# A change to a kernel

A Trainium2 kernel in raw Bass. Each change is traced through the code before it is run; then its result is given, and at the end why.

## The inputs

The reference program's inputs, by name, type and shape:

~~~text
L0_attn_x: float32 [16, 512, 128]
L0_attn_qkv_w: float32 [128, 128]
L0_attn_temp: float32 [16, 1]
L0_attn_out_w: float32 [128, 128]
L0_attn_out_b: float32 [128]
L0_ffn_W1: float32 [4, 128, 512]
L0_ffn_b1: float32 [4, 512]
L0_ffn_W2: float32 [4, 512, 128]
L0_ffn_b2: float32 [4, 128]
L0_ffn_Wg: float32 [128, 4]
L0_ffn_bg: float32 [4]
L1_attn_w_qkv: float32 [128, 384]
L1_attn_w_proj: float32 [128, 128]
L1_attn_b_proj: float32 [128]
L1_ffn_expert_sel: float32 [32, 128]
L1_ffn_keys: float32 [32, 128, 64]
L1_ffn_values: float32 [32, 64, 128]
~~~

## The kernel

This version passes the check below. Parts that the changes do not touch are left out, as marked.

~~~python
from contextlib import ExitStack
import numpy as np
import concourse.bass as bass
from concourse import mybir
ALU = mybir.AluOpType
ACT = mybir.ActivationFunctionType
AXX = mybir.AxisListType.X
F32 = mybir.dt.float32
F32R = mybir.dt.float32r
BF16 = mybir.dt.bfloat16
FP16 = mybir.dt.float16
P = 128
D = 128
BATCH, SEQ = 16, 512
BLK = SEQ // P
TILES = BATCH
PAIRS = TILES // 2
HEADS, HD = 16, 8
E0, FF0 = 4, 512
FB0 = FF0 // P
E1, FF1 = 32, 64
FB1 = E1 * FF1 // P
PER1 = P // FF1
TOP1 = 4
LEAD = 4
RING1 = 8
BIG = 3.0e38
LN_EPS = 1e-5
GROUPS, HPG = 4, 4
# ... lines 30 to 36 stand in the diff
KIND = (0, 1, 0, 3, 4, 3)
HP = 2
def token_constants():
    c = {}
    c["ident"] = np.eye(P, dtype=np.float32)
    s = np.zeros((P, E0, P), np.float32)
    for e in range(E0):
        s[e, e, :] = 1
    c["sel_expert"] = s.reshape(P, -1)
    s = np.zeros((P, FB1, P), np.float32)
    for part in range(3):
        for e in range(E1):
            s[part * E1 + e, e // PER1, (e % PER1) * FF1:(e % PER1 + 1) * FF1] = 1
# ... lines 50 to 54 left out
    for j in range(HPG):
        small[32 * j + 3 * HD, 10] = 1
    for ch in range(P):
        small[ch, 16 + ch // HD] = 1
# ... lines 59 to 61 left out
    for ch in range(P):
        s[ch // HD, ch] = 1
    c["head_rows"] = s
    s = np.zeros((P, GROUPS, 4, P), np.float32)
    for g in range(GROUPS):
        for j in range(HPG):
            for d in range(HD):
                ch, r = (HPG * g + j) * HD + d, 32 * j + d
                s[ch, g, 0, r] = s[ch, g, 0, r + HD] = 1
                s[ch, g, 1, r + 2 * HD] = 1
                s[ch, g, 2, r] = s[ch, g, 2, r + 2 * HD] = 1
                s[ch, g, 3, r + HD] = 1
    c["stack"] = s.reshape(P, -1)
    theta = (np.float32(1.0) / np.float32(10000.0) ** (np.arange(0, HD, 2, dtype=np.float32) / np.float32(HD))
             * np.float32(3.0)).astype(np.float32)
    ang = (np.arange(SEQ, dtype=np.float32)[:, None] * theta[None, :]).astype(np.float32)
    cos, sin = np.cos(ang.astype(np.float64)), np.sin(ang.astype(np.float64))
    col = np.arange(SEQ)
    pos = BLK * (col % P) + col // P
    ch = np.arange(P) % HD
# ... lines 82 to 85 left out
def macaron(nc, x_in, w, const, out):
    whole = ExitStack()
    with whole:
        def sem(name):
            return whole.enter_context(nc.semaphore(name))
        def persistent(name, shape, dt=F32):
            return whole.enter_context(nc.sbuf_tensor(name, shape, dt))
        ps = whole.enter_context(nc.psum_tensor("ps", [P, 8, 512], F32))
# ... lines 94 to 103 left out
        xnT = persistent("xnT", [P, SEQ])
        xnT_hl = [persistent(f"xnT_hl{b}", [P, 2, SEQ], F32R) for b in range(2)]
# ... lines 106 to 110 left out
        def early_sb(name, shape, dt=F32):
            return early.enter_context(nc.sbuf_tensor(name, shape, dt))
# ... lines 113 to 126 left out
        onehotT = [early_sb(f"onehotT{b}", [P, SEQ], BF16) for b in range(2)]
# ... lines 128 to 130 left out
        temp_b = early_sb("temp_b", [P, HEADS])
        temp_ind = early_sb("temp_ind", [P, HEADS])
# ... lines 133 to 138 left out
        def ffn0_sb(name, shape, dt=F32):
            return ffn0_own.enter_context(nc.sbuf_tensor(name, shape, dt))
        x_masked = [ffn0_sb(f"x_masked{b}", [P, E0, 2, SEQ], F32R) for b in range(2)]
        g32 = ffn0_sb("g32", [P, FB0, SEQ])
        g_hi = ffn0_sb("g_hi", [P, FB0, SEQ], F32R)
        g_lo = ffn0_sb("g_lo", [P, FB0, SEQ], F32R)
        ffn0_own.close()
        att0_own = ExitStack()
        def att0_sb(name, shape, dt=F32):
            return att0_own.enter_context(nc.sbuf_tensor(name, shape, dt))
        w32 = [att0_sb(f"w32_{b}", [P, SEQ]) for b in range(4)]
        wsq = [att0_sb(f"wsq{b}", [P, SEQ]) for b in range(4)]
        norm2 = att0_sb("norm2", [P, 1])
        inv2 = att0_sb("inv2", [P, 1])
        norm_ind = att0_sb("norm_ind", [P, HEADS])
        smax = att0_sb("smax", [P, BLK])
        sexp = att0_sb("sexp", [P, BLK, HEADS])
        ssum = att0_sb("ssum", [P, BLK])
        pi = [att0_sb(f"pi{b}", [P, BLK, P]) for b in range(2)]
        piT = att0_sb("piT", [P, SEQ])
        pi_rows = att0_sb("pi_rows", [P, SEQ])
        pi_sum = att0_sb("pi_sum", [P, 1])
        prod = att0_sb("prod", [P, SEQ])
        dots = att0_sb("dots", [P, 4])
        outT = att0_sb("outT", [P, SEQ])
        att0_own.close()
        early.close()
        def ffn1_memory():
            with ExitStack() as own:
                def sb(name, shape, dt=F32):
                    return own.enter_context(nc.sbuf_tensor(name, shape, dt))
                m = dict(
# ... lines 171 to 174 left out
                    gateT=[sb(f"gateT{b}", [P, SEQ], BF16) for b in range(2)],
                    relu=sb("relu", [P, 4, SEQ]), m32=sb("m32", [P, RING1, SEQ]),
                    hi=sb("hi", [P, RING1, SEQ], F32R), lo=sb("lo", [P, RING1, SEQ], F32R),
                    yT=sb("yT", [P, SEQ]))
            return m
        ffn1_mem = ffn1_memory()
        late = ExitStack()
        def late_sb(name, shape, dt=F32):
            return late.enter_context(nc.sbuf_tensor(name, shape, dt))
        w_qk = late_sb("w_qk", [P, 4, 2, P], F32R)
        w_v = late_sb("w_v", [P, P])
        w_o = late_sb("w_o", [P, P])
        out_b1 = late_sb("out_b1", [P, D])
        stack_sel = late_sb("stack_sel", [P, GROUPS, 4, P], F32R)
        cos_t = late_sb("cos_t", [P, SEQ])
        sin_t = late_sb("sin_t", [P, SEQ])
# ... lines 191 to 200 stand in the diff
        prob = late_sb("prob", [P, HP, BLK, SEQ])
        prob_lo = late_sb("prob_lo", [P, HP, BLK, SEQ], FP16)
        v32 = late_sb("v32", [P, BLK, D])
        vrest = late_sb("vrest", [P, 2, BLK, D])
        v_parts = [late_sb(f"v_parts{b}", [P, BLK, HEADS, VC], BF16) for b in range(2)]
        o_sum = late_sb("o_sum", [P, HPG * BLK, HD])
        o_rcp = late_sb("o_rcp", [P, HPG * BLK])
        o_all = late_sb("o_all", [P, BLK, D])
        oT = late_sb("oT", [P, SEQ])
        late.close()
        x_first, x_rest, w_in, stage_free = sem("x_first"), sem("x_rest"), sem("w_in"), sem("stage_free")
        consts, setup = sem("consts"), sem("setup")
# ... lines 213 to 216 left out
        def sig(ph, name):
            ph = KIND[ph]
            if (ph, name) not in signals:
                signals[ph, name] = sem(f"{name}_{ph}")
            return signals[ph, name]
# ... lines 222 to 270 left out
        PASS1, PASS2, OB, MISC = 0, 2, 6, 7
        def prob_hi(s):
            return prob[:, s].bitcast(BF16).rearrange("p b (n two) -> p b n two", two=2)[:, :, :, 1]
        def wide(bank, rows=P, dt=F32):
            v = ps[0:rows, bank, :]
            return v if dt == F32 else v.bitcast(dt)
        def rows4(bank):
            return ps[:, bank, :].rearrange("p (b n) -> p b n", b=BLK)
# ... lines 279 to 326 left out
        def _(pool):
# ... lines 328 to 360 left out
            for ph in range(3):
                if ph == 1:
                    for b in range(2):
                        last = pool.memset(pi[b][:], 0.0)
                    last.then_inc(sig(1, "zeroed"), 1)
# ... lines 366 to 373 left out
            for ph in (3, 4, 5):
                if ph in FFN1_PH:
# ... lines 376 to 378 left out
                    last.then_inc(sig(ph, "zeroed"), 1)
                    over_tiles(pool, ph, *low_parts(ph, m))
                else:
                    def bias(t):
# ... lines 383 to 400 left out
                    def value_rest(t, p, i):
                        pool.wait_ge(sig(4, "v_part"), t * 2 + i + 1)
                        parts = v_parts[p][:, :, :, HD * i:HD * i + HD]
                        cur = v32 if i == 0 else vrest[:, 0]
                        pool.tensor_tensor(vrest[:, i].rearrange("p b (h d) -> p b h d", d=HD),
                                           cur[:].rearrange("p b (h d) -> p b h d", d=HD), parts,
                                           ALU.subtract).then_inc(sig(4, "v_rest"), 1)
                    def step4(t, p, h, more):
# ... lines 409 to 411 left out
                        if h == 3 and more:
                            bias(n)
                        if h in (6, 8) and more:
                            rope_sum(n, h // 8)
                        pool.wait_ge(sig(4, "prob"), t * 2 * HEADS + 2 * h + 2)
                        s, kb = h % HP, slice(BLK - POOL_KB, BLK)
                        pool.tensor_tensor(prob_lo[:, s, kb], prob[:, s, kb], prob_hi(s)[:, kb],
                                           ALU.subtract).then_inc(sig(4, "lo_pool"), 1)
                        if h == 4 and more:
                            x_low(n, q)
                        if h in (7, 8) and more:
                            rope_low(n, q, h - 7)
                        if h in (9, 12) and more:
# ... lines 425 to 431 stand in the diff
                        bias(t)
                        x_low(t, p)
# ... lines 434 to 440 stand in the diff
                            step4(t, p, h, True)
                    def body4(t, p, more):
                        for h in range(EARLY, HEADS):
                            step4(t, p, h, more)
                        if more:
                            for h in range(EARLY):
                                step4(t + 1, 1 - p, h, two_more(t))
                    over_tiles(pool, 4, head4, body4)
                barrier(pool, ph + 1)
        @block.scalar
        def _(act):
            def copy(o, i):
                return act.activation(o, i, ACT.Copy)
            def transposed(ph, t, p):
                act.wait_ge(sig(ph, "tr"), t + 1)
                copy(xnT[:], wide(TR)).then_inc(sig(ph, "xnT"), 1)
                copy(xnT_hl[p][:, 0, :], wide(TR)).then_inc(sig(ph, "x_hi"), 1)
            def ffn0(ph):
                def hot(t, p):
                    act.wait_ge(sig(ph, "hotT"), t + 1)
                    src = wide(SM, dt=BF16)[0:3 * E0, 512:1024]
# ... lines 462 to 467 left out
                def body(t, p, more):
                    for fb in range(FB0):
                        act.wait_ge(sig(ph, "h"), t * FB0 + fb + 1)
                        act.activation(g32[:, fb, :], wide(H0 + fb % 2), ACT.Gelu).then_inc(sig(ph, "gelu"), 1)
# ... lines 472 to 478 left out
            def ffn1(ph):
# ... lines 480 to 483 left out
                def gateT(t, p):
                    act.wait_ge(sig(ph, "gT"), t + 1)
                    copy(m["gateT"][p][0:3 * E1, :], wide(TR, dt=BF16)[0:3 * E1, 0:512])\
# ... lines 487 to 490 left out
                def y_out(t):
                    act.wait_ge(sig(ph, "y"), t + 1)
                    copy(m["yT"][:], wide(Y1)).then_inc(sig(ph, "yT"), 1)
                def step(t, p, fb, more, before=None):
                    act.wait_ge(sig(ph, "h"), t * FB1 + fb + 1)
                    act.activation(m["relu"][:, fb % 4, :], wide(h1_bank[fb]), ACT.Relu)\
# ... lines 497 to 499 left out
                    elif before is not None:
                        high(before, FB1 - 1)
# ... lines 502 to 507 left out
                def head(t, p):
                    transposed(ph, t, p)
                    sigmoid(t, p)
                    act.wait_ge(sig(ph, "zeroed"), 1 + FIRST[ph] // TILES)
# ... lines 512 to 514 left out
                def body(t, p, more):
                    for fb in range(LEAD, FB1):
                        step(t, p, fb, more)
                    if more:
                        for fb in range(LEAD):
                            if fb == LEAD - 1:
                                y_out(t)
                            step(t + 1, 1 - p, fb, True, before=t)
# ... lines 523 to 526 left out
            def attention0():
                ph = 1
                def step(t, k, here):
                    if here(0):
                        act.wait_ge(sig(ph, "piT"), t + 1)
                        copy(piT[:], wide(PT)).then_inc(sig(ph, "piT_sb"), 1)
# ... lines 533 to 537 left out
                    if here(0):
                        act.wait_ge(sig(ph, "pi_rows"), t + 1)
                        act.activation(pi_rows[:], wide(PR), ACT.Copy, accum_out=pi_sum[:])\
                           .then_inc(sig(ph, "pi_sum"), 1)
                    if here(2):
                        act.wait_ge(sig(ph, "w"), t + 3)
                        a = (k + 2) % 4
                        act.activation(wsq[a][:], wide(WT), ACT.Square, accum_out=norm2[:])\
                           .then_inc(sig(ph, "wsq"), 1)
                        copy(w32[a][:], wide(WT)).then_inc(sig(ph, "w32"), 1)
                three_deep(act, step)
            def attention1():
                ph = 4
                one_row = small[:, 10:11]
# ... lines 552 to 564 stand in the diff
                    copy(xnT_hl[p][:, 0, :], wide(MISC)).then_inc(sig(ph, "x_hi"), 1)
                def head_b(t, p):
                    act.wait_ge(sig(ph, "v"), t + 1)
                    copy(v32[:], rows4(MISC)).then_inc(sig(ph, "v32"), 1)
                    part(t, p, 0)
                def part(t, p, i):
                    if i > 0:
                        act.wait_ge(sig(ph, "v_rest"), 2 * t + i)
                    else:
                        act.wait_ge(sig(ph, "v32"), t + 1)
                    src = v32 if i == 0 else vrest[:, i - 1]
                    copy(v_parts[p][:, :, :, HD * i:HD * i + HD], src[:].rearrange("p b (h d) -> p b h d", d=HD))\
                        .then_inc(sig(ph, "v_part" if i < 2 else "v_parts"), 1)
                def rope_high(t, p, a):
                    act.wait_ge(sig(ph, "rope_sum"), t * 2 + a + 1)
                    copy(qk_hl[p][:, a, 0], rope[:, 2]).then_inc(sig(ph, "qk_hi"), 1)
                def exps(t, h):
                    s = h % HP
                    for half in range(2):
                        act.wait_ge(sig(ph, "st"), t * 2 * HEADS + 2 * h + half + 1)
                        b0 = PASS2 + 2 * half
                        act.activation(prob[:, s, 2 * half:2 * half + 2, :], ps[:, b0:b0 + 2, :], ACT.Exp,
                                       scale=SCALE).then_inc(sig(ph, "prob"), 1)
                def project(t):
                    act.wait_ge(sig(ph, "oT"), t + 1)
                    copy(oT[:], wide(MISC)).then_inc(sig(ph, "oT_sb"), 1)
                def step(t, p, h, more, before=None):
# ... lines 592 to 598 stand in the diff
                            project(before)
                    if h == 3:
                        queries(t, 1, q_sh[:, 1, :], "qsh")
# ... lines 602 to 608 stand in the diff
                        queries(t, 2, q_sh[:, 0, :], "qsh")
                    if h in (7, 8) and more:
                        rope_high(n, q, h - 7)
# ... lines 612 to 618 stand in the diff
                        queries(t, 3, q_sh[:, 1, :], "qsh")
# ... lines 620 to 626 stand in the diff
                        part(n, q, 2)
                    if h == 15 and more:
                        queries(n, 0, q_sh[:, 0, :], "qsh")
                def head(t, p):
                    head_a(t, p)
                    head_b(t, p)
                    for a in range(2):
# ... lines 634 to 643 stand in the diff
                        step(t, p, h, True)
                def body(t, p, more):
                    for h in range(EARLY, HEADS):
                        step(t, p, h, more)
                    if more:
                        for h in range(EARLY):
                            step(t + 1, 1 - p, h, two_more(t), before=t)
                    else:
                        project(t)
                over_tiles(act, ph, head, body)
            ffn0(0)
            barrier(act, 1)
# ... lines 656 to 666 left out
        def _(dve):
# ... lines 668 to 689 left out
            def normalise(ph, t, part):
# ... lines 691 to 700 left out
                else:
                    dve.wait_ge(sig(ph, "rstd"), t + 1)
                    for b in range(BLK):
                        last = dve.tensor_scalar(xn[:, b, :], x_block(ph, t, b),
                                                 meanvar[:, b, 0:1], rstd[:, b:b + 1],
                                                 ALU.subtract, ALU.mult)
# ... lines 707 to 710 left out
            def bias_parts():
# ... lines 712 to 720 left out
                for k in range(2):
                    once.step(dve.tensor_scalar(bias_r[:, 0, k], bias_p[:, 0, k], small[:, 3 * k:3 * k + 1],
                                                None, ALU.mult))
                    once.settle()
                    once.step(dve.scalar_tensor_tensor(out=bias_r[:, 1, k], in0=bias_p[:, 1, k],
                                                       scalar=small[:, 3 * k + 1:3 * k + 2],
                                                       in1=bias_r[:, 0, k], op0=ALU.mult, op1=ALU.add))
                    once.settle()
                    once.step(dve.scalar_tensor_tensor(out=bias_m[:, k], in0=bias_p[:, 2, k],
                                                       scalar=small[:, 3 * k + 2:3 * k + 3],
                                                       in1=bias_r[:, 1, k], op0=ALU.mult, op1=ALU.add))
# ... lines 732 to 734 left out
            def attention0_weights():
                dve.wait_ge(consts, 16 * 6)
                once.step(dve.tensor_tensor(temp_ind[:], temp_b[:], small[:, 16:16 + HEADS], ALU.mult))
# ... lines 738 to 741 left out
            def ffn0(ph):
                rc = Chain(dve, sig(ph, "route_steps"), 8)
                ac = Chain(dve, sig(ph, "add_steps"), BLK * E0)
                def route(t, p):
                    rc.tile(t)
                    dve.wait_ge(sig(ph, "lg"), t + 1)
                    lg = ps[:, SM, 0:BLK * E0].rearrange("p (b e) -> p b e", e=E0)
# ... lines 749 to 751 left out
                    rc.step(dve.tensor_reduce(best[:], logit[:], AXX, ALU.max))
# ... lines 753 to 756 left out
                    rc.step(dve.tensor_tensor(equal[:], equal[:], small[:, 6:10].unsqueeze(1).broadcast_to(bc),
                                              ALU.mult))
                    rc.settle()
                    rc.step(dve.tensor_reduce(first[:], equal[:], AXX, ALU.max))
# ... lines 761 to 764 left out
                    rc.step(dve.tensor_scalar(half_hot[p][:], logit[:], 0.5, None, ALU.mult))
# ... lines 766 to 770 left out
                def masked(t, p, e):
                    dve.wait_ge(sig(ph, "mask"), t * E0 + e + 1)
                    dve.tensor_tensor(x_masked[p][:, e], xnT_hl[p][:].bitcast(F32),
                                      wide(MASK + e % 2).unsqueeze(1).broadcast_to([P, 2, SEQ]),
                                      ALU.mult).then_inc(sig(ph, "x_masked"), 1)
# ... lines 776 to 778 left out
                def add_y(t, p, tb):
                    dve.wait_ge(sig(ph, "y"), t * BLK + tb + 1)
                    xt = x_block(ph, t, tb)
                    for e in range(E0):
                        last = dve.scalar_tensor_tensor(
                            out=xt, in0=ps[:, Y0 + tb % 2, e * D:e * D + D].unsqueeze(1),
                            scalar=half_hot[p][:, tb, e:e + 1],
                            in1=xt, op0=ALU.mult, op1=ALU.add)
# ... lines 787 to 835 left out
            def ffn1(ph):
                m = ffn1_mem
                rc = Chain(dve, sig(ph, "route_steps"), 11)
                def top(t, stage):
# ... lines 840 to 855 left out
                    if stage == 2:
# ... lines 857 to 860 left out
                        rc.step(dve.tensor_tensor(m["gate"][:], m["gate"][:], m["sig"][:], ALU.mult))
# ... lines 862 to 867 left out
                def gate_part(part):
                    rest = [m["gate"][:], m["rest"][:, 0], m["rest"][:, 1]]
                    to = m["parts"][:, :, E1 * part:E1 * part + E1]
                    rc.settle()
                    rc.step(copy(to, rest[part]))
                    if part < 2:
                        rc.settle()
                        rc.step(sub(rest[part + 1], rest[part], to))
# ... lines 876 to 880 left out
                def add_y(t):
                    dve.wait_ge(sig(ph, "y_rows"), t + 1)
                    dve.scalar_tensor_tensor(out=x_tile(ph, t), in0=rows4(TR), scalar=0.5, in1=x_tile(ph, t),
                                             op0=ALU.mult, op1=ALU.add).then_inc(sig(ph, "x_done"), 4)
                def step(t, p, fb, more, before=None):
# ... lines 886 to 888 left out
                    dve.tensor_tensor(m["m32"][:, fb % RING1], m["relu"][:, fb % 4], wide(G1 + fb % 2),
                                      ALU.mult).then_inc(sig(ph, "m"), 1)
                    if fb > 0:
                        low(t, fb - 1)
                    elif before is not None:
                        low(before, FB1 - 1)
# ... lines 895 to 906 left out
                def body(t, p, more):
                    for fb in range(LEAD, FB1):
                        step(t, p, fb, more)
                    if more:
                        for fb in range(LEAD):
                            step(t + 1, 1 - p, fb, True, before=t)
# ... lines 913 to 916 left out
            def attention0():
# ... lines 918 to 920 left out
                def scaled(t):
# ... lines 922 to 928 left out
                    hc.step(dve.tensor_scalar(norm_ind[:], temp_ind[:], inv2[:], None, ALU.mult))
                    hc.settle()
                    dve.sem_inc(sig(ph, "norm_ind"), 1)
                bc = [P, BLK, HEADS]
                def shifted(t):
                    dve.wait_ge(sig(ph, "s"), t + 1)
                    s = ps[:, SC, 0:BLK * HEADS].rearrange("p (b h) -> p b h", h=HEADS)
                    hc.step(dve.tensor_reduce(smax[:], s, AXX, ALU.max))
# ... lines 937 to 939 left out
                def softmax(t, p):
                    dve.wait_ge(sig(ph, "s_exp"), t + 1)
                    hc.step(dve.tensor_reduce(ssum[:], sexp[:], AXX, ALU.add))
# ... lines 943 to 945 left out
                    hc.step(dve.tensor_tensor(pi[p][:, :, 0:HEADS], sexp[:],
                                              ssum[:].unsqueeze(2).broadcast_to(bc), ALU.mult))
                    hc.settle()
                    dve.sem_inc(sig(ph, "pi"), 1)
                def minus_attn(t, k):
# ... lines 951 to 953 left out
                    bc_.step(dve.tensor_tensor_reduce(out=prod[:], in0=wsq[k][:], in1=pi_rows[:], scale=1.0,
                                                      scalar=0.0, op0=ALU.mult, op1=ALU.add,
                                                      accum_out=dots[:, 0:1]))
                    bc_.step(dve.tensor_scalar(dots[:, 1:2], pi_sum[:], 1e-8, -1.0, ALU.add, ALU.mult))
# ... lines 958 to 960 left out
                    bc_.step(dve.tensor_scalar(dots[:, 3:4], dots[:, 0:1], dots[:, 2:3], -1.0,
                                               ALU.mult, ALU.add))
# ... lines 963 to 965 left out
                def attended(t, k):
                    dve.wait_ge(sig(ph, "w32"), t + 1)
                    dve.scalar_tensor_tensor(out=outT[:], in0=w32[k][:], scalar=dots[:, 0:1], in1=pi_rows[:],
                                             op0=ALU.mult, op1=ALU.mult).then_inc(sig(ph, "outT"), 1)
# ... lines 970 to 1002 left out
                once.step(sub(w_qk[:, :, 1], qk_stage, w_qk[:, :, 0].bitcast(F32)))
                once.step(copy(ident_r[:], ident[:]))
                once.settle()
                dve.sem_inc(sig(4, "weights"), 1)
            def attention1():
                ph = 4
                def rotary(t, i):
                    dve.wait_ge(sig(ph, "qk"), t * 4 + i + 1)
                    if i == 2:
                        dve.wait_ge(sig(ph, "rope_sum"), t * 2 + 1)
                    dve.tensor_tensor(rope[:, i % 2], wide(MISC), (cos_t, sin_t)[i % 2][:],
                                      ALU.mult).then_inc(sig(ph, "qk_read"), 1)
# ... lines 1015 to 1027 stand in the diff
                    sub(prob_lo[:, s, kb], prob[:, s, kb], prob_hi(s)[:, kb]).then_inc(sig(ph, "lo_dve"), 1)
                def output(t, g):
                    dve.wait_ge(sig(ph, "pv"), (t * GROUPS + g + 1) * HPG)
                    o = ps[:, OB, 0:HPG * BLK * VC].rearrange("p (n c) -> p n c", c=VC)
                    dve.tensor_reduce(o_sum[:], o[:, :, 0:3 * HD].rearrange("p n (k d) -> p n d k", k=3),
                                      AXX, ALU.add)
                    dve.reciprocal(o_rcp[:], o[:, :, 3 * HD]).then_inc(sig(ph, "o_read"), 1)
                    dve.wait_ge(sig(ph, "o_read"), t * GROUPS + g + 1)
                    to = o_all[:].rearrange("p b (h d) -> p h b d", d=HD)[:, HPG * g:HPG * g + HPG]
                    src = o_sum[:].rearrange("p (j b) d -> p j b d", j=HPG)
                    rcp = o_rcp[:].rearrange("p (j b) -> p j b", j=HPG)
                    last = dve.tensor_tensor(to, src, rcp.unsqueeze(3).broadcast_to([P, HPG, BLK, HD]), ALU.mult)
                    if g == GROUPS - 1:
                        last.then_inc(sig(ph, "o_all"), 1)
                def head(t, p):
                    normalise(ph, t, 0)
                    normalise(ph, t, 1)
# ... lines 1045 to 1054 stand in the diff
                    dve.wait_ge(sig(ph, "y"), t + 1)
                    dve.wait_ge(sig(ph, "biased"), t + 1)
                    dve.tensor_tensor(x_tile(ph, t), x_tile(ph, t), rows4(MISC), ALU.add)\
                       .then_inc(sig(ph, "x_done"), 4)
                def step(t, p, h, more, before=None):
                    n = t + 1
                    if h == 1 and more:
                        normalise(ph, n, 0)
                    if h == 2 and more:
                        normalise(ph, n, 1)
                    ahead = h + AHEAD
                    if ahead < HEADS or more:
                        maxima(t + ahead // HEADS, ahead % HEADS // HPG, ahead % HPG, (0, 1))
                    if h in (6, 7, 8) and more:
                        rotary(n, {6: 0, 7: 2, 8: 3}[h])
                    if h >= 1:
                        low(t, h - 1)
                    elif before is not None:
                        low(before, HEADS - 1)
                    if h == 6 and more:
                        rotary(n, 1)
                    if ahead < HEADS or more:
                        maxima(t + ahead // HEADS, ahead % HEADS // HPG, ahead % HPG, (2, 3))
                    if h % HPG == 0 and h > 0:
                        output(t, h // HPG - 1)
                    if h == 0 and before is not None:
# ... lines 1081 to 1088 stand in the diff
                    if more:
                        for h in range(EARLY):
                            step(t + 1, 1 - p, h, two_more(t), before=t)
                    else:
                        low(t, HEADS - 1)
                        output(t, GROUPS - 1)
                        add_projected(t)
                over_tiles(dve, ph, head, body)
            ffn0(0)
            attention0_weights()
            unstage(3, (flat(sel_gate[:]),))
            unstage(4, (keys_hl[:, 0], keys_hl[:, 1]))
            unstage(5, (flat(vals_hl[:, 0]), flat(vals_hl[:, 1])))
            barrier(dve, 1)
            dve.wait_ge(sig(1, "zeroed"), 1)
# ... lines 1104 to 1114 left out
        def _(pe):
# ... lines 1116 to 1124 left out
            def route(ph, t, weights, n):
                pe.wait_ge(sig(ph, "xnT"), t + 1)
                for b in range(BLK):
                    dst = ps[:, SM, b * E0:b * E0 + E0] if n == E0 else rows4(SM)[:, b, 0:n]
                    last = pe.matmul(dst, xnT[:, b * P:b * P + P], weights, start=True, stop=True)
                last.then_inc(sig(ph, "lg"), 1)
            def ffn0(ph):
                def hotT(t):
                    pe.wait_ge(sig(ph, "hot"), t + 1)
                    dst = wide(SM, dt=BF16)[0:3 * E0, 512:1024]
# ... lines 1135 to 1137 left out
                def mask(t, p, e):
# ... lines 1139 to 1142 left out
                    pe.matmul(wide(MASK + e % 2), sel_expert[:, e], onehotT[p][:], start=True, stop=True)\
                      .then_inc(sig(ph, "mask"), 1)
                def up(t, p, fb):
                    dst = wide(H0 + fb % 2)
# ... lines 1147 to 1149 left out
                    for e in range(E0):
                        if fb == 0:
                            pe.wait_ge(sig(ph, "x_masked"), t * E0 + e + 1)
                        c = slice(fb * P, fb * P + P)
# ... lines 1154 to 1156 left out
                def down(t, tb):
                    dst = wide(Y0 + tb % 2)
# ... lines 1159 to 1163 left out
                    c = slice(tb * P, tb * P + P)
# ... lines 1165 to 1205 left out
            def ffn1(ph):
                m = ffn1_mem
                def gateT(t, p):
                    pe.wait_ge(sig(ph, "gates"), t + 1)
                    for b in range(BLK):
                        last = pe.transpose(wide(TR, dt=BF16)[0:3 * E1, b * P:b * P + P], m["parts"][:, b],
                                            ident_b[:])
                    last.then_inc(sig(ph, "gT"), 1)
                def up(t, p, fb):
# ... lines 1215 to 1219 left out
                    c = slice(fb * P, fb * P + P)
                    three(wide(h1_bank[fb]), keys_hl[:, 0, c], keys_hl[:, 1, c], xnT_hl[p][:, 0],
# ... lines 1222 to 1226 left out
                    pe.matmul(wide(G1 + fb % 2), sel_gate[:, fb], m["gateT"][p][:], start=True, stop=True)\
                      .then_inc(sig(ph, "h"), 1)
                def down(t, fb):
# ... lines 1230 to 1235 left out
                    last = three(wide(Y1), vals_hl[:, 0, fb], vals_hl[:, 1, fb], m["hi"][:, s], m["lo"][:, s],
# ... lines 1237 to 1239 left out
                def step(t, p, fb, more, before=None):
                    if before is not None and fb == LEAD - 1:
                        down(before, fb - LEAD + FB1)
# ... lines 1243 to 1245 left out
                    elif before is not None and fb < LEAD - 1:
                        down(before, fb - LEAD + FB1)
# ... lines 1248 to 1264 left out
                def body(t, p, more):
                    for fb in range(LEAD, FB1):
                        step(t, p, fb, more)
                    for fb in range(LEAD):
                        if more:
                            step(t + 1, 1 - p, fb, True, before=t)
# ... lines 1271 to 1274 left out
            def attention0():
                ph = 1
                def step(t, k, here):
# ... lines 1278 to 1282 left out
                    if here(1):
                        pe.wait_ge(sig(ph, "norm_ind"), t + 2)
                        for b in range(BLK):
                            last = pe.matmul(ps[:, SC, b * HEADS:b * HEADS + HEADS],
# ... lines 1287 to 1297 left out
                    if here(0):
                        pe.wait_ge(sig(ph, "piT_sb"), t + 1)
                        pe.matmul(wide(PR), head_rows[:], piT[:], start=True, stop=True)\
                          .then_inc(sig(ph, "pi_rows"), 1)
                    if here(2):
                        pe.wait_ge(sig(ph, "x_lo"), t + 3)
                        xh = xnT_hl[k % 2]
                        three(wide(WT), qkvT_hl[:, 0], qkvT_hl[:, 1], xh[:, 0], xh[:, 1])\
                            .then_inc(sig(ph, "w"), 1)
                three_deep(pe, step)
            def attention1():
                ph = 4
                def queries(t, g, p, name):
                    s = stack_sel[:, g]
                    if g == 0:
                        pe.wait_ge(sig(ph, "qk_hl"), 2 * t + 2)
                    pe.matmul(wide(MISC), s[:, 0], qk_hl[p][:, 1, 0], start=True, stop=False)
                    last = pe.matmul(wide(MISC), s[:, 1], qk_hl[p][:, 1, 1], start=False, stop=True)
                    if name == "qsh":
                        for b in range(BLK):
                            last = pe.matmul(rows4(MISC)[:, b], shift[:, g % 2, b], ident_r[:], start=False,
                                             stop=True, skip_group_check=True)
                    last.then_inc(sig(ph, name), 1)
                def keys(t, g, p):
                    s = stack_sel[:, g]
                    if g == 0:
                        pe.wait_ge(sig(ph, "qk_hl"), 2 * t + 1)
# ... lines 1325 to 1337 stand in the diff
                        pe.wait_ge(sig(ph, "qsh_sb"), t * GROUPS + h // HPG + 1)
# ... lines 1339 to 1346 stand in the diff
                    pe.wait_ge(sig(ph, "lo_pool"), t * HEADS + h + 1)
                    pe.wait_ge(sig(ph, "lo_dve"), t * HEADS + h + 1)
                    g, s = h // HPG, h % HP
                    if h % HPG == 0 and g > 0:
                        pe.wait_ge(sig(ph, "o_read"), t * GROUPS + g)
                    if h == 0:
                        pe.wait_ge(sig(ph, "v_parts"), t + 1)
                    hi = prob_hi(s)
                    for qb in range(BLK):
                        o0 = ((h % HPG) * BLK + qb) * VC
                        dst = ps[:, OB, o0:o0 + VC]
                        c = slice(qb * P, qb * P + P)
# ... lines 1359 to 1363 left out
                def head_v(t, p):
                    pe.wait_ge(sig(ph, "x_hi"), t + 1)
                    for b in range(BLK):
                        last = pe.matmul(rows4(MISC)[:, b], xnT[:, b * P:b * P + P], w_v[:], start=True,
                                         stop=True)
                    last.then_inc(sig(ph, "v"), 1)
                def head_qk(t, p, i):
                    if i == 0:
                        pe.wait_ge(sig(ph, "x_lo"), t + 1)
                    three(wide(MISC), w_qk[:, i, 0], w_qk[:, i, 1], xnT_hl[p][:, 0], xnT_hl[p][:, 1])\
                        .then_inc(sig(ph, "qk"), 1)
                def bank_read(name, count):
                    pe.wait_ge(sig(ph, name), count)
                def attended(t):
                    pe.wait_ge(sig(ph, "o_all"), t + 1)
                    for b in range(BLK):
                        last = pe.transpose(rows4(MISC)[:, b], o_all[:, b], ident[:])
                    last.then_inc(sig(ph, "oT"), 1)
                def project(t):
                    pe.wait_ge(sig(ph, "oT_sb"), t + 1)
                    for b in range(BLK):
                        last = pe.matmul(rows4(MISC)[:, b], oT[:, b * P:b * P + P], w_o[:], start=True,
# ... lines 1386 to 1392 stand in the diff
                    if h == 0:
# ... lines 1394 to 1400 stand in the diff
                    if h == 3:
                        bank_read("qs_sb", g4 + 3)
                        shifted(t, 1, p)
                    if h == 4:
                        if more:
                            bank_read("x_hi", n + 1)
                        else:
# ... lines 1408 to 1414 stand in the diff
                        head_qk(n, q, 1)
                    if h == 7:
                        if more:
                            bank_read("qk_read", n * 4 + 3)
                        else:
                            bank_read("qs_sb", g4 + 4)
                        shifted(t, 2, p)
                    if h == 9 and more:
# ... lines 1423 to 1429 stand in the diff
                            bank_read("qs_sb", n * GROUPS + 1)
                        else:
                            bank_read("qsh_sb", g4 + 3)
                        shifted(t, 3, p)
                    if h == 12 and more:
# ... lines 1435 to 1441 stand in the diff
                        shifted(n, 0, q)
                def late_work(t, p, h, more, before):
                    n, q, g4 = t + 1, 1 - p, t * GROUPS
                    if h == 1 and before is not None:
                        bank_read("qs_sb", g4 + 3)
                        attended(before)
                    if h == 3 and more:
                        bank_read("qsh_sb", g4 + 2)
                        transpose_in(ph, n, MISC)
                    if h == 5 and more:
                        bank_read("qs_sb", g4 + 4)
                        head_qk(n, q, 0)
                    if h == 6 and more:
                        bank_read("qk_read", n * 4 + 2)
                        head_qk(n, q, 2)
                    if h == 7 and more:
                        bank_read("qsh_sb", g4 + 3)
                        head_qk(n, q, 3)
                    if h == 8 and more:
                        bank_read("qk_read", n * 4 + 4)
                        head_v(n, q)
                def step(t, p, h, more, before=None):
                    first = h == 0 and before is None
                    ahead = h + AHEAD
                    scores = ahead < HEADS or more
                    t1, g, j = t + ahead // HEADS, ahead % HEADS // HPG, ahead % HPG
                    pass2(t, h, 0, first)
                    small_work(t, p, h, more, before)
# ... lines 1470 to 1476 left out
                    elif before is not None:
                        values(before, HEADS - 1, 1 - p)
                    pass1_ahead(t, h + 1, more)
                    late_work(t, p, h, more, before)
                def pass1_ahead(t, h, more):
                    ahead = h + AHEAD
                    if ahead < HEADS or more:
                        pass1(t + ahead // HEADS, ahead % HEADS // HPG, ahead % HPG, (0, 1))
                def head(t, p):
                    transpose_in(ph, t, MISC)
                    pe.wait_ge(sig(ph, "weights"), 1)
                    head_v(t, p)
                    bank_read("v_part", 2 * t + 1)
                    head_qk(t, p, 0)
                    for i in range(1, 4):
                        bank_read("qk_read", t * 4 + i)
                        head_qk(t, p, i)
                    bank_read("qk_read", t * 4 + 4)
                    for g in range(2):
# ... lines 1496 to 1502 stand in the diff
                        if h == HPG:
                            shifted(t, 0, p)
                        pass1(t, h // HPG, h % HPG)
                    pe.wait_ge(sig(ph, "qsh_sb"), t * GROUPS + 1)
                    pass1_ahead(t, 0, True)
                    for h in range(EARLY):
                        step(t, p, h, True)
                def body(t, p, more):
                    for h in range(EARLY, HEADS):
                        step(t, p, h, more)
                    if more:
                        for h in range(EARLY):
                            step(t + 1, 1 - p, h, two_more(t), before=t)
                    else:
                        values(t, HEADS - 1, p)
# ... lines 1518 to 1532 left out
def kernel(**inputs):
# ... lines 1534 to 1537 left out
    qkv = a("L1_attn_w_qkv").reshape(D, 3, HEADS, HD // 2, 2)
    swapped = qkv[..., ::-1]
    w_qk = np.stack([qkv[:, 1], swapped[:, 1], qkv[:, 0], swapped[:, 0]], axis=1).reshape(D, 4 * P)
    data = {
# ... lines 1542 to 1546 left out
        "out_b0": a("L0_attn_out_b"), "temp": a("L0_attn_temp").reshape(HEADS),
# ... lines 1548 to 1560 left out
    out = nc.dram_tensor("out_0", (BATCH, SEQ, D), F32, kind="ExternalOutput").ap()
    const = {k[2:]: v for k, v in d.items() if k.startswith("c_")}
    weights = dict(
# ... lines 1564 to 1574 left out
        staged_late=[(const["stack"], GROUPS * 4 * P), (d["w_qk"], 4 * P)],
# ... lines 1576 to 1579 left out
~~~

## The check

Each version is built for the chip and then run in the instruction-level simulator with its race detector on. The run must end, and the outputs must be finite and agree with the reference within bounds. A version can fail by a data race, a semaphore race, a deadlock, NaN or inf, wrong values, a read of memory that it has not written, or a refusal by the build. The simulator fills memory that was never written with NaN and refuses most reads of bytes that still belong to an earlier tile. The race detector takes semaphore waits and drains, with what follows from them, as order. Queue order serves between TensorE's matmuls and transposes, except in the row-tile case below; on another engine it does not order a compute instruction's write after an earlier compute instruction's read, whatever the distance. It also counts as data races, when nothing orders them, two engines on one PSUM bank and 32-partition quadrant, reads included; two matmuls from different row tiles of one tiling mode into one bank and quadrant; and two Pool instructions in which different Q7 cores both read or both write the same 16 partitions, the cores being counted from each operand's start partition. A wait on an engine's compute instruction covers its earlier compute instructions. Most reads of SBUF or PSUM bytes last written under another tensor's name are refused, padding included.

## Change 1, to the kernel above

~~~diff
--- before.py
+++ after.py
@@ -30,7 +30,7 @@
 VC = 3 * HD + 1
 SCALE = HD ** -0.5
 POOL_FB = (2, 5, 8, 11, 14)
-POOL_KB = 2
+POOL_KB = 3
 AHEAD = 5
 EARLY = 3
 FIRST = (0, 0, TILES, 0, 0, TILES)
@@ -191,10 +191,9 @@
         rope = late_sb("rope", [P, 3, SEQ])
         qk_hl = [late_sb(f"qk_hl{b}", [P, 2, 2, SEQ], F32R) for b in range(2)]
         ident_r = late_sb("ident_r", [P, P], F32R)
-        k_pad = late_sb("k_pad", [P, HEADS, SEQ], F32R)
+        k_st = late_sb("k_st", [P, GROUPS, SEQ], F32R)
         q_st = late_sb("q_st", [P, 2, SEQ], F32R)
         q_sh = late_sb("q_sh", [P, 2, SEQ], F32R)
-        qmax = late_sb("qmax", [P, 2, HPG, BLK])
         shift = late_sb("shift", [P, 2, BLK, P], F32R)
         with ExitStack() as once_own:
             stage_l = [once_own.enter_context(nc.sbuf_tensor(f"stage_l{b}", [P, 2048], F32)) for b in range(2)]
@@ -425,7 +424,7 @@
                             value_rest(n, q, (h - 9) // 3)
                     def head4(t, p):
                         rstd_of(4)(t, p)
-                        pool.memset(shift[:].bitcast(F32), 0.0)
+                        pool.memset(shift[:].bitcast(F32), 0.0).then_inc(sig(4, "zeroed"), 1)
                         for b in range(2):
                             pool.memset(v_parts[b][:, :, :, VC - 1:VC], 1.0)
                         pool.wait_ge(sig(4, "tables"), 16 * 5)
@@ -434,7 +433,6 @@
                         for a in range(2):
                             rope_sum(t, a)
                             rope_low(t, p, a)
-                        pool.memset(k_pad[:].bitcast(F32), 0.0).then_inc(sig(4, "zeroed"), 1)
                         for i in range(2):
                             value_rest(t, p, i)
                         for h in range(EARLY):
@@ -552,13 +550,10 @@
                 def queries(t, g, dst, name):
                     act.wait_ge(sig(ph, name), t * GROUPS + g + 1)
                     copy(dst, wide(MISC)).then_inc(sig(ph, name + "_sb"), 1)
-                def key_pads(t, g):
+                def key_stack(t, g):
                     act.wait_ge(sig(ph, "ks"), t * GROUPS + g + 1)
-                    for j in range(HPG):
-                        r = slice(32 * j, 32 * j + 32)
-                        last = act.activation(k_pad[r, HPG * g + j, :], ps[r, MISC, :], ACT.Identity,
-                                              bias=one_row[r])
-                    last.then_inc(sig(ph, "k_pad"), 1)
+                    act.activation(k_st[:, g, :], wide(MISC), ACT.Identity, bias=one_row)\
+                       .then_inc(sig(ph, "k_st"), 1)
                 def head_a(t, p):
                     act.wait_ge(sig(ph, "tr"), t + 1)
                     copy(xnT[:], wide(MISC)).then_inc(sig(ph, "xnT"), 1)
@@ -592,7 +587,7 @@
                     n, q = t + 1, 1 - p
                     exps(t, h)
                     if h == 0:
-                        key_pads(t, 2)
+                        key_stack(t, 2)
                     if h == 1:
                         queries(t, 2, q_st[:, 0, :], "qs")
                         if before is not None:
@@ -602,7 +597,7 @@
                     if h == 3 and more:
                         head_a(n, q)
                     if h == 4:
-                        key_pads(t, 3)
+                        key_stack(t, 3)
                     if h == 5:
                         queries(t, 3, q_st[:, 1, :], "qs")
                     if h == 7:
@@ -612,7 +607,7 @@
                     if h == 8 and more:
                         head_b(n, q)
                     if h == 9 and more:
-                        key_pads(n, 0)
+                        key_stack(n, 0)
                     if h == 10 and more:
                         queries(n, 0, q_st[:, 0, :], "qs")
                     if h == 11:
@@ -620,7 +615,7 @@
                         if more:
                             part(n, q, 1)
                     if h == 12 and more:
-                        key_pads(n, 1)
+                        key_stack(n, 1)
                     if h == 13 and more:
                         queries(n, 1, q_st[:, 1, :], "qs")
                     if h == 14 and more:
@@ -634,10 +629,9 @@
                         rope_high(t, p, a)
                     for i in (1, 2):
                         part(t, p, i)
-                    act.wait_ge(sig(ph, "zeroed"), 1)
-                    key_pads(t, 0)
+                    key_stack(t, 0)
                     queries(t, 0, q_st[:, 0, :], "qs")
-                    key_pads(t, 1)
+                    key_stack(t, 1)
                     queries(t, 1, q_st[:, 1, :], "qs")
                     queries(t, 0, q_sh[:, 0, :], "qsh")
                     for h in range(EARLY):
@@ -1015,13 +1009,9 @@
                 def maxima(t, g, j, blocks=range(BLK)):
                     for b in blocks:
                         dve.wait_ge(sig(ph, "s1"), (t * GROUPS + g) * 16 + 4 * j + b + 1)
-                        dve.tensor_reduce(qmax[:, g % 2, j, b:b + 1], wide(PASS1 + b % 2), AXX,
-                                          ALU.max).then_inc(sig(ph, "qmax"), 1)
-                def minus_max(t, g):
-                    dve.wait_ge(sig(ph, "qmax"), (t * GROUPS + g + 1) * 16)
-                    to = shift[:, g % 2].rearrange("p b (j r) -> p b j r", r=32)[:, :, :, 3 * HD]
-                    dve.tensor_scalar(to, qmax[:, g % 2].rearrange("p j b -> p b j"), -1.0, None,
-                                      ALU.mult).then_inc(sig(ph, "shift"), 1)
+                        c = 32 * j + 3 * HD
+                        dve.tensor_reduce(shift[:, g % 2, b, c:c + 1], wide(PASS1 + b % 2), AXX,
+                                          ALU.max, negate=True).then_inc(sig(ph, "qmax"), 1)
                 def low(t, h):
                     dve.wait_ge(sig(ph, "prob"), t * 2 * HEADS + 2 * h + 1)
                     s, kb = h % HP, slice(0, BLK - POOL_KB)
@@ -1045,10 +1035,9 @@
                     attention1_weights()
                     for i in range(4):
                         rotary(t, i)
+                    dve.wait_ge(sig(ph, "zeroed"), 1)
                     for h in range(AHEAD):
                         maxima(t, h // HPG, h % HPG)
-                        if h == HPG - 1:
-                            minus_max(t, 0)
                     for h in range(EARLY):
                         step(t, p, h, True)
                 def add_projected(t):
@@ -1081,8 +1070,6 @@
                         output(before, GROUPS - 1)
                     if h == 2 and before is not None:
                         add_projected(before)
-                    if ahead % HPG == HPG - 1 and (ahead < HEADS or more):
-                        minus_max(t + ahead // HEADS, ahead % HEADS // HPG)
                 def body(t, p, more):
                     for h in range(EARLY, HEADS):
                         step(t, p, h, more)
@@ -1325,13 +1312,15 @@
                     pe.matmul(wide(MISC), s[:, 2], qk_hl[p][:, 0, 0], start=True, stop=False)
                     pe.matmul(wide(MISC), s[:, 3], qk_hl[p][:, 0, 1], start=False, stop=True)\
                       .then_inc(sig(ph, "ks"), 1)
+                def rows(j):
+                    return slice(32 * j, 32 * j + 32)
                 def pass1(t, g, j, blocks=range(BLK)):
                     if j == 0 and 0 in blocks:
                         pe.wait_ge(sig(ph, "qs_sb"), t * GROUPS + g + 1)
                     for b in blocks:
                         if not (isinstance(t, int) and t == g == 0 and 4 * j + b < 2):
                             pe.wait_ge(sig(ph, "qmax"), (t * GROUPS + g) * 16 + 4 * j + b - 1)
-                        pe.matmul(wide(PASS1 + b % 2), q_st[:, g % 2, b * P:b * P + P], k_pad[:, HPG * g + j],
+                        pe.matmul(wide(PASS1 + b % 2), q_st[rows(j), g % 2, b * P:b * P + P], k_st[rows(j), g],
                                   start=True, stop=True).then_inc(sig(ph, "s1"), 1)
                 def pass2(t, h, half, first=False):
                     if h % HPG == 0 and half == 0:
@@ -1339,8 +1328,8 @@
                     for b in (2 * half, 2 * half + 1):
                         if b % 2 == 0 and not first:
                             pe.wait_ge(sig(ph, "prob"), t * 2 * HEADS + 2 * h - 1 + b // 2)
-                        last = pe.matmul(wide(PASS2 + b), k_pad[:, h, b * P:b * P + P],
-                                         q_sh[:, (h // HPG) % 2], start=True, stop=True)
+                        last = pe.matmul(wide(PASS2 + b), k_st[rows(h % HPG), h // HPG, b * P:b * P + P],
+                                         q_sh[rows(h % HPG), (h // HPG) % 2], start=True, stop=True)
                         if b % 2:
                             last.then_inc(sig(ph, "st"), 1)
                 def values(t, h, p):
@@ -1386,7 +1375,7 @@
                                          stop=True)
                     last.then_inc(sig(ph, "y"), 1)
                 def shifted(t, g, p):
-                    pe.wait_ge(sig(ph, "shift"), t * GROUPS + g + 1)
+                    pe.wait_ge(sig(ph, "qmax"), (t * GROUPS + g + 1) * 16)
                     queries(t, g, p, "qsh")
                 def small_work(t, p, h, more, before):
                     n, q, g4 = t + 1, 1 - p, t * GROUPS
@@ -1394,7 +1383,7 @@
                         bank_read("qsh_sb", g4 + 1)
                         keys(t, 2, p)
                     if h == 1:
-                        bank_read("k_pad", g4 + 3)
+                        bank_read("k_st", g4 + 3)
                         queries(t, 2, p, "qs")
                     if h == 2 and before is not None:
                         project(before)
@@ -1408,7 +1397,7 @@
                             bank_read("qsh_sb", g4 + 2)
                         keys(t, 3, p)
                     if h == 5:
-                        bank_read("k_pad", g4 + 4)
+                        bank_read("k_st", g4 + 4)
                         queries(t, 3, p, "qs")
                     if h == 6 and more:
                         bank_read("qk_read", n * 4 + 1)
@@ -1423,7 +1412,7 @@
                         bank_read("v_part", n * 2 + 1)
                         keys(n, 0, q)
                     if h == 10 and more:
-                        bank_read("k_pad", n * GROUPS + 1)
+                        bank_read("k_st", n * GROUPS + 1)
                         queries(n, 0, q, "qs")
                     if h == 11:
                         if more:
@@ -1435,7 +1424,7 @@
                         bank_read("qsh_sb", g4 + 4)
                         keys(n, 1, q)
                     if h == 13 and more:
-                        bank_read("k_pad", n * GROUPS + 2)
+                        bank_read("k_st", n * GROUPS + 2)
                         queries(n, 1, q, "qs")
                     if h == 15 and more:
                         bank_read("qs_sb", n * GROUPS + 2)
@@ -1496,7 +1485,7 @@
                         if g == 1:
                             bank_read("qs_sb", t * GROUPS + 1)
                         keys(t, g, p)
-                        bank_read("k_pad", t * GROUPS + g + 1)
+                        bank_read("k_st", t * GROUPS + g + 1)
                         queries(t, g, p, "qs")
                     bank_read("qs_sb", t * GROUPS + 2)
                     for h in range(AHEAD):
~~~

### Trace

1. Hunks in order.
- `POOL_KB` 2→3: Pool's slice of `prob_lo` becomes kb 1..3, DVE's becomes kb 0.
- `k_pad` [P,16,512] becomes `k_st` [P,4,512]; `qmax` tile removed; later `late` addresses shift.
- Pool: the `shift` memset now carries `zeroed`; the `k_pad` memset is removed.
- ACT: `key_stack` is one 128-partition activation MISC→`k_st[:, g]`, signal `k_st`; call sites renamed; ACT's `zeroed` wait removed.
- DVE: `maxima` writes the negated max straight into `shift[:, g%2, b, c]`; `minus_max`, its calls and signal `shift` removed; a `zeroed` wait added.
- PE: `pass1` and `pass2` take 32-partition operands `rows(j)`; `shifted` waits on `qmax`; the `bank_read` names change.

2. `zeroed` for phase 4. `KIND[4] = 4`, so it has its own semaphore, with one increment in `head4` before and after the change. The waiter moves from ACT to DVE, value 1. The old increment came after the `v_parts` ones-column memsets and covered them. Is that cover lost? PE's `values` waits `lo_pool`, incremented by a later Pool compute instruction, and a wait on it covers earlier compute instructions. That closes it. `k_st` needs no zeroing: `key_stack` writes all 128 partitions of group g before `k_st` is raised. `rope_low` and `value_rest` become Pool neighbours; `value_rest` opens with its `v_part` wait.

3. `POOL_KB = 3`. DVE: `slice(0, 1)`, waits `prob ≥ 32t+2h+1` (half 0, blocks 0-1). Pool: `slice(1, 4)`, waits `32t+2h+2` (both halves). The written slices are disjoint and cover 0..3, and each reader's wait covers its blocks. No gap remains.

4. `qmax` counts. The increments are unchanged, 16 per group. `shifted(t,g)` waits `(4t+g+1)*16`: t=0,g=0 gives 16; t=0,g=1 gives 32; t=15,g=3 gives 1024. Each is the last `maxima` of the group, the value `minus_max` used. Can PE reach it? Group 1's last head is 7, so ahead=7 at step h=2, and `shifted(t,1,p)` is at h=3. Group 2 ends at head 11 (h=6), shifted at h=7. Group 3 ends at h=10, shifted at h=11. Group 0 of n ends at ahead=19 (h=14), shifted at h=15. In `head`, `shifted(t,0,p)` comes at h=4, after `pass1` of heads 0..3. No wait precedes its producer in these lines.

5. Write-after-read on `shift`. `maxima` for group G+2 overwrites slot G%2, which PE read in `shifted(G)`. Group 2, j=0 is ahead=8: `pass1_ahead(t, 3)` at the end of step 2, while `shifted(t,0)` ran in `head` or at h=15 of the previous tile. Group 3, j=0 is issued at the end of step 6, after `shifted(t,1)` at h=3. Group 0 of n is issued at the end of step 10, after h=7. Group 1 of n (ahead=20) is issued at the end of step 14, after h=11. DVE waits `s1` from that later matmul, which covers the earlier reads. All four close.

6. Write-after-read on `k_st`. `key_stack(n,0)` at h=9 waits `ks` from `keys(n,0,q)`, issued after `pass2` of heads 0..3. `key_stack(n,1)` at h=12 follows heads 4..7. Groups 2 and 3 are rewritten at h=0 and h=4 of the next tile, after heads 8..15. The `ks` wait orders each.

7. Values. Head j's stacked rows are `32j..32j+23`, with the ones row at `32j+24` from `small[:,10]`. The old form multiplied a zero-padded 128-row key against the full stack; the new one contracts only those 32 rows, giving the same sum. `shift` column `c = 32j+24` lands through the `ident_r` matmul on partition `32j+24` of `q_sh`, opposite the ones row. The arithmetic agrees. Start partitions 0/32/64/96 are the legal tile positions. `tensor_reduce` with `negate=True` into an F32R column is new; the old code wrote that tile by `tensor_scalar`. On `negate` the Trainium skill does not say, so this stays open.

8. Row tiles. The Trainium skill, "PSUM — Partial Sum Buffer", states that TensorE writes from different row tiles into one bank and quadrant collide unless software synchronises them. The check withdraws queue order across row tiles.
`pass1`, banks 0 and 1: matmul index i = 16G+4j+b waits `qmax ≥ i-1`, so maxima 0..i-2 are done. Maximum i-2 waited `s1 ≥ i-1`, the completion of the previous writer of the same bank. For j=0,b=2 → j=1,b=0 (i=2 → i=4): wait 3, maximum 2 done, matmul 2 complete. Ordered through DVE.

9. `pass2` writes banks `PASS2+b` = 2..5, all four quadrants, row tile h%4. Head h, b=0 waits `prob ≥ 32t+2h-1`, the exp of (h-1, half 0), which waited `st` of that half; `st` is raised by the b=1 matmul and covers b=0. For h=1: wait 1, so banks 2 and 3 of head 0 are complete and read. For b=2: wait `32t+2h`, the exp of (h-1, half 1), covering banks 4 and 5. For t=1,h=0: waits 31 and 32, head 15 of tile 0, row tile 3 → 0. Each change of row tile on a bank passes through ACT's read. The half-1 call and its `first` argument are in left-out lines 1470-1476; the printed wait gives `≥ 0` for t=0,h=0,b=2, which is harmless.

10. Neighbouring matmuls on PE. `pass1` (row tile of `ahead`) and `pass2` (row tile of h) may overlap but use banks 0-1 against 2-5. `values` writes OB=6 and `small_work` writes MISC=7, both full-array. No bank is shared between row tiles without a semaphore chain.

11. Do steps 5 and 6 survive the loss of queue order across row tiles? Step 5 orders a full-array read against a later 32-row matmul's `s1`; step 6 orders 32-row reads against a later full-array `ks`. The Trainium skill, "TensorE: Matmul & The Clock Gate", states that matmuls start and end in program order, and the check says a wait on a compute instruction covers earlier compute instructions of that engine. Step 6 also has a second chain: ACT itself waited `st` of those heads in `exps` before `key_stack`. For `q_st` and `q_sh`, ACT's rewrites wait `qs`/`qsh` from later full-array matmuls, which cover the earlier tiled reads. Read-after-write on `k_st` in `pass1`: PE's `bank_read("k_st", …)` precedes `queries`, hence both passes. These hold.

12. First users of banks 0-5 in phase 4 follow the phase barrier. SBUF shrinks by 24 KiB per partition. `k_st`, `shift`, `q_st` and `q_sh` are written under their own names before any read: `shift` whole by the memset, which DVE's `zeroed` wait orders before the first `maxima`, and PE reads it after `qmax`. The moved addresses of later tiles overlap earlier-phase memory differently; the staging lines are partly left out.

13. Weighing. No certain fault was found. The riskiest new access is the row-tiled matmul into a bank last written from another row tile; `pe.wait_ge(sig(ph, "qmax"), … 4*j + b - 1)` closes it for banks 0-1 and the `prob` wait closes it for banks 2-5. Residual risks are a build refusal (`negate`, F32R reduce output, float32r operands on 32-row tiles at partition 96) and a detector report across row tiles. The forecast is a pass.

Verdict before the run: it passes the check (chance of passing: 66 in 100).

### Result

The version failed with a data race.

~~~text
PsumBankConflict: PSUM bank conflict (core 0): PE WRITE(ps) and the earlier DVE READ(ps) both use PSUM bank 7, partitions 0-31, and nothing orders them: the earlier instruction is DVE instruction #3097 and engine PE is only synchronized with DVE instructions through #3096.
Prior Instruction I-6004 : DVE TensorTensor out=[dt.float32@x_set:R[DVE_tmp_6009][[8192, 128], [1, 512]]] in=[dt.float32@x_set:R[DVE_tmp_6009][[8192, 128], [1, 512]], dt.float32@ps_set+3584:[[4096, 128], [1, 512]]] op=AluOpType.add  update:S[x_done_4]+=4
Current Instruction I-11198 :  PE Matmult wait:S[qmax_4]>=R[PE_tmp_11183] out=[dt.float32@ps_set+3584:[[4096, 128], [1, 512]]] in=[dt.float32r@qk_hl1_set+1024:[[2048, 128], [1, 512]], dt.float32r@stack_sel_set+512:[[2048, 128], [1, 128]]] start_tensor_calc=True stop_tensor_calc=False tile_size=(128, 128) tile_position=(0, 0) 
~~~

## Trying a fix

The message puts a PE write and DVE instruction #3097, a read, on bank 7 (`MISC`), PE being synchronized only through #3096. The read is the add in `add_projected`. The matmul, with `stack_sel` offset 512 (group 1) and its `qmax` wait, is `shifted(t, 1, p)` at h=3. In DVE's step 2, group 1's last `maxima` comes first, then `add_projected(before)`, then formerly `minus_max`. The old `shift` wait therefore covered the add; the new `qmax` wait in `shifted` stops before it, and `qs_sb` orders only ACT. PE must wait for `x_done`: 4 per tile, so `g4` = 4t once tile t-1 is added. This keeps DVE's order and removal of `minus_max`. At h=7, `qk_read` `n * 4 + 3` covers the rotary reads; h=11 and h=15 follow no uncovered DVE read of bank 7.

~~~diff
--- before.py
+++ after.py
@@ -1390,4 +1390,6 @@
                     if h == 3:
                         bank_read("qs_sb", g4 + 3)
+                        if before is not None:
+                            bank_read("x_done", g4)
                         shifted(t, 1, p)
                     if h == 4:
~~~

The new wait names the increment carried by the bank 7 read, so `shifted(t, 1, p)` follows it. The add needs `y` from `project(before)`, which PE issues at h=2, and no result of h=3, so no cycle is expected; the former `shift` wait implied the same order. `x_done_4` likely has no other increments. Later tiles, a hidden row-tile report or wrong values remain the main risks, but a pass is more likely. Chance of passing: 82 in 100.

The patched version failed with a data race.

~~~text
PsumBankConflict: PSUM bank conflict (core 0): PE WRITE(ps) and the earlier DVE READ(ps) both use PSUM bank 7, partitions 0-31, and nothing orders them: the earlier instruction is DVE instruction #3097 and engine PE is only synchronized with DVE instructions through #3096. Two engines may not access one 2048-byte PSUM bank within the same 32-partition quadrant at the same time, reads included and whether or not their bytes overlap (here partitions 0-127 on DVE and 0-127 on PE): the bank is one single-ported RAM per partition and the hardware does not arbitrate. On trn2 the NEFF runs to completion and NRT reports TRAINIUM_NC_ERROR_TYPE_PSUM_COLLISION (NRT_EXEC_COMPLETED_WITH_ERR, code 1004), a colliding read can return corrupted data and a colliding Activation or DVE write is mostly dropped; measured for every pairing of a PE write, an Activation read or write and a DVE read or write in one block, clean across quadrants and across banks. Order the two with a semaphore wait, or put them on different banks. (neuron-cc's scheduler fences such pairs, in a pass concourse does not run; Tile
~~~

### A second try, on top of the first

The first try's cause stands, but its patch fell short: the same DVE read, #3097, is unordered against a PE write of bank 7, with PE again synchronized only through #3096. The message is cut before the PE instruction; `shifted(t, 1, p)` remains the likely one. `before` reaches `step` only in the loops over `range(EARLY)`, with `EARLY = 3`, so for h=0, 1 and 2. Step 3 comes from `body` without it, so `before is not None` was always false there and the added wait was never built. The wait belongs where `before` is known: late in step 2, after PE issued `project(before)` and before any h=3 write. There t names the new tile, so `g4` = 4t counts the adds of tiles 0 to t-1, and is at least 4. The dead lines go.

~~~diff
--- before.py
+++ after.py
@@ -1390,6 +1390,4 @@
                     if h == 3:
                         bank_read("qs_sb", g4 + 3)
-                        if before is not None:
-                            bank_read("x_done", g4)
                         shifted(t, 1, p)
                     if h == 4:
@@ -1437,4 +1435,6 @@
                         bank_read("qs_sb", g4 + 3)
                         attended(before)
+                    if h == 2 and before is not None:
+                        bank_read("x_done", g4)
                     if h == 3 and more:
                         bank_read("qsh_sb", g4 + 2)
~~~

The wait is now built in every step 2 that follows another tile, so each h=3 write of bank 7 comes after the add. By then PE has issued `project(before)` and likely the group 1 matmuls that DVE's preceding `maxima` needs, so no cycle is expected. `x_done_4` must rise only by 4 per tile. Later tiles may still hide a row-tile report or wrong values, but a pass is more likely. Chance of passing: 84 in 100.

The patched version passed the check.

The pass confirms that the `x_done` wait late in step 2 orders bank 7; the patched version was not run on a chip. It cures the fault and keeps the whole change. Two premises of the second try rest on left-out lines: that nothing else increments phase 4's `x_done`, and that PE issues the second-half matmuls for group 1's last maxima before the new wait. The run ended and reported no race, which fits both but does not print them. The first forecast's "so `shifted(t, 1, p)` follows it" was false: that wait was never built. Given up is overlap of the add with PE's `pass2(t, 3, 0)`. An unguarded wait directly before `shifted(t, 1, p)` would also serve, untested with its count of 0 at t=0.

## Why change 1 failed

By the check's rule, a wait on an engine's compute instruction covers its earlier compute instructions and says nothing of later ones. Before the change, `minus_max` raised `shift` after the bank 7 read, and that alone protected it.

A chip would be exposed too (not run): the Trainium skill, "PSUM — Partial Sum Buffer", states that a TensorE write overlapping a VectorE read of one bank and quadrant raises a collision error and mostly corrupts the read.

The trace in hindsight. Step 4 went wrong: "Each is the last `maxima` of the group, the value `minus_max` used." The counts are right, but the step asked only whether the wait can be met. It assumed that waiting on `qmax` equals waiting on `shift`, and never listed the DVE instructions between the last `maxima` and the removed `minus_max` call.

The diff context of the DVE `step` shows `if h == 2 and before is not None:` with `add_projected(before)` directly above the removed call. Step 4 itself placed group 1's end at h=2 and `shifted(t,1,p)` at h=3.

Step 10 noted that "`small_work` writes MISC=7" and compared only PE writers. No step walked the DVE readers of bank 7, although `add_projected` reads `rows4(MISC)` and no printed PE wait of the failing version names `x_done`.

Step 13's "No certain fault was found" missed a gap present at every tile with a predecessor. The row-tile risk it ranked first stands in the patched version too and was not reported.

To carry over. When a wait is moved to a signal raised earlier on the same engine, list the instructions between the new and the old signal point. Check whether the waiter relied on any of them, reads of a shared PSUM bank above all.
